# Two mean-aggregation graph layers and a GCN layer with normalization

A Trainium2 kernel in raw Bass, and a series of changes to it. Each change is traced through the code, then its result is given.

The SP queue loads feature tiles, weight blocks and adjacency panels from DRAM; PE multiplies float32r high and low operand parts into PSUM banks, and ACT and DVE read the banks out into SBUF. The first layer's self part is stored to DRAM in blocks, which a loop over 32 `H_BLOCKS` fetches back and adds to the neighbour part before a Relu. The second layer's linear products run as seven block products per weight matrix over rotating PSUM banks, followed by ten MEAN1 tiles over bank pairs and a normalization. A GCN stage then gathers over the out-adjacency, adds the residual `y_scr` and normalizes again. Named semaphores order every reuse of a buffer or bank between the engines and the DMAs.

## The inputs

The reference program's inputs, by name, type and shape:

~~~text
x: float32 [1250, 1024]
src: int32 [20000]
dst: int32 [20000]
L0_gnn_W_self0: float32 [1024, 1024]
L0_gnn_W_neigh0: float32 [1024, 1024]
L0_gnn_b0: float32 [1024]
L0_gnn_W_self1: float32 [1024, 1024]
L0_gnn_W_neigh1: float32 [1024, 1024]
L0_gnn_b1: float32 [1024]
L1_gnn_W: float32 [1024, 1024]
L1_gnn_b: float32 [1024]
~~~

## The kernel

This version passes the check below. Parts that the changes do not touch are left out, as marked.

~~~python
from contextlib import ExitStack
import concourse.bass as bass
from concourse import mybir
P = 128
T = 128
EP = 125
BANK = 512
WINDOW = 48
NO_NODE = 4095
SKIP = 1 << 22
KEY_SHIFT = 2048
EPS = 1e-5
F32 = mybir.dt.float32
F32R = mybir.dt.float32r
I32 = mybir.dt.int32
ACT = mybir.ActivationFunctionType
ALU = mybir.AluOpType
AX_X = mybir.AxisListType.X
def build(nc, x, src, dst, w_self0, w_neigh0, b0, w_self1, w_neigh1, b1, w_gcn, b_gcn, out):
    N, D = x.shape
    E = src.shape[0]
    NT = -(-N // T)
    LAST = N - (NT - 1) * T
    KD = D // P
    EC = E // EP
    GROUPS = NT
    RUN = EC // GROUPS
    HALO = RUN + 2 * WINDOW
    PER = NT * T
    PW = 2 * T
    PANEL = PER * PW
    PSIZE = NT * PW
    CELLS = PER * PER
    PAD_E = E + 2 * WINDOW
    KEY_LOAD, PAIR_KEYS = 1000, 8
    WIDE = 4 * T
    assert D == KD * P and E == EC * EP and EC == GROUPS * RUN and PER * KD == NT * D
    assert N < KEY_SHIFT - 1 and SKIP > CELLS and WIDE == BANK and KD == 8 and NT == 10
    CHUNKS = ((0, 2), (2, 4), (6, 2), (8, 2))
    CHUNKS0 = ((0, 4), (4, 4), (8, 2))
    NEEDS = (3, 7, 9, GROUPS)
    LATE_K = (4, 5, 6, 7, 0, 1, 2, 3)
    BLOCK_ORDER = (6, 4, 5, 7, 0, 1, 2, 3)
    MEAN1_PAIRS = (1, 2, 0, 1, 2, 0, 1, 2, 0, 2)
    N0, S0, GCN = range(3)
    HALF = NT // 2
    KH = KD // 2
    HD = D // 2
    XOP = HALF * KH * 2 * T
    WOP = KH * 2 * HD
    OPS = NT * D
    PRODUCT_BANKS = ((0, 1, 2, 3, 4), (0, 1, 2, 3, 4), (5, 6, 7, 0, 1), (2, 3, 4, 5, 6), (7, 0, 1, 2, 3), (7, 0, 1, 2, 3), (4, 5, 6, 7, 0))
    assert NT == 2 * HALF and KD == 2 * KH and HALF == 5 and XOP + WOP <= OPS and HD == BANK
    with ExitStack() as ctx:
        def sb(name, shape, dt):
            return ctx.enter_context(nc.sbuf_tensor(name, shape, dt))
        def sem(name):
            return ctx.enter_context(nc.semaphore(name))
        def sems(name, n):
            return [sem(f"{name}{i}") for i in range(n)]
        def dram(name, shape, dt=F32):
            return nc.dram_tensor(name, shape, dt, kind="Internal").ap()
# ... lines 63 to 72 left out
        U_AT, WX_AT, R_AT, E_AT, END = (base + n for n in (0, 81920, 163840, 188416, 197120))
        sb("arena", [P, (END - base) // 4], F32)
        def at(name, shape, dt, offset):
            return nc.alloc_sbuf_tensor_at(name, shape, dt, offset=offset)
        u = at("u", [P, 2, NT, 2, HD], F32R, U_AT)
# ... lines 78 to 85 left out
        key = at("key", [P, GROUPS, HALO], F32, E_AT)
        same_eq = at("same_eq", [P, RUN, WINDOW], F32, E_AT + 4480)
        repeat = at("repeat", [P, 4, RUN], F32, E_AT + 7552)
        pairs = at("pairs", [P, EC], F32, E_AT + 7808)
        late = at("late", [P, 2, D], F32, E_AT)
        spare = [at(f"spare{i}", [P, D], F32, U_AT + (i + 1) * 4 * OPS - 4 * D) for i in range(2)]
        w = wx[:, 0:KD * 2 * D].rearrange("p (k h d) -> p k h d", k=KD, h=2)
        xs = wx[:, KD * 2 * D:2 * OPS].rearrange("p (s k j) -> p s k j", s=2, k=KD)
        ones_r = sb("ones_r", [P, P], F32R)
        bias = sb("bias", [P, D], F32)
        ident = sb("ident", [P, P], F32)
        b0r = sb("b0r", [KD, P], F32)
        b0c = sb("b0c", [P, KD], F32)
# ... lines 99 to 117 left out
        rstd = sb("rstd", [P, 2], F32)
        eps = sb("eps", [P, 1], F32)
        scrap_dve = sb("scrap_dve", [P, 1], F32)
        scrap_act = sb("scrap_act", [P, 1], F32)
        ps = ctx.enter_context(nc.psum_tensor("ps", [P, 8, BANK], F32))
        u_flat = u[:, :, :, :, :].rearrange("p a t h d -> p (a t h d)")
        raw_slots = [raw[:, 0, :], raw[:, 1, :], outb[:, 0, :], outb[:, 1, :], late[:, 0, :], late[:, 1, :]]
        E_WORDS = GROUPS * HALO
        EDGES_AT, KEYS_AT = 6 * D, 7 * D + BANK
        e_dst = u_flat[:, EDGES_AT:EDGES_AT + E_WORDS].bitcast(I32).rearrange("p (g c) -> p g c", g=GROUPS)
        e_src = u_flat[:, KEYS_AT:KEYS_AT + E_WORDS].bitcast(I32).rearrange("p (g c) -> p g c", g=GROUPS)
        pad_ids = u_flat[0:1, EDGES_AT:EDGES_AT + 4 * WINDOW].bitcast(I32)
        ZERO_RUN = CELLS // P // 4
# ... lines 131 to 133 left out
        def panels_at(region, first, n):
            return region[:, first:first + n * PSIZE].rearrange("p (n k j) -> p k n j", n=n, k=NT)
        m1_panels = [panels_at(wx, OPS + PSIZE * i, n) for i, n in ((0, 1), (1, 2), (0, 1), (2, 1))]
        XT_AT = KD * 2 * D
# ... lines 138 to 149 left out
        def left_part(features, nodes):
            return ht[:, features * KH:(features + 1) * KH, nodes * HALF * T:(nodes + 1) * HALF * T]
        def by_pair(part):
            return part.rearrange("p k (q j) -> p q k j", j=T)
# ... lines 154 to 157 left out
        def product_bank(g, i, p):
            return (PRODUCT_BANKS[i][p] + g) % 8
        def copied(g, i, p):
            return (bank_copied, HALF * (2 * g + i) + p + 1)
        def summed(g, i, p):
            return (combined, HALF * (5 * g + i - 2) + p + 1)
        def yd_of(t):
            first = OPS + 2 * D * t if t < HALF else 2 * D * (t - HALF)
            return wx[:, first:first + 2 * D].rearrange("p (h d) -> p h d", h=2)
        def quarter(buf, j):
            return buf.rearrange("p a d -> p (a d)")[:, j * BANK:j * BANK + WIDE]
        staged = [quarter(outb[:, :, :], j) for j in range(4)]
        fetched = [quarter(xin[:, :, :], j) for j in range(4)]
        fetched_half = [xin[:, :, :].rearrange("p a d -> p (a d)")[:, j * 2 * T:(j + 1) * 2 * T] for j in range(8)]
        g_out = [buf.rearrange("p (n h j) -> p n h j", h=2, j=T)
                 for buf in (outb[:, 0, :], outb[:, 1, :], raw[:, 0, :], dinv_row[:, :, :].rearrange("p a j -> p (a j)"))]
        def by_tile(ap):
            return ap.rearrange("p (n j) -> p n j", j=T)
        def rows(t):
            return LAST if t == NT - 1 else T
        def pair_bank(i):
            return ps[:, 2 * i:2 * i + 2, :].rearrange("p a b -> p (a b)")
        def acc_pair(q, t):
            if q == N0:
                return t % 2
            if q == GCN:
                return (1, 3, 0)[t % 3]
            return MEAN1_PAIRS[t]
        def acc_index(q, t):
            return {N0: 0, "MEAN1": NT, GCN: 2 * NT}[q] + t
        edges_pad = sem("edges_pad")
        edges_copied = sem("edges_copied")
        edges_in = sem("edges_in")
        pads_set = sem("pads_set")
# ... lines 192 to 207 left out
        same = sem("same")
        batch_ready = sem("batch_ready")
        prescattered = sem("prescattered")
        scattered_in = sems("scattered_in", 4)
        scattered_out = sem("scattered_out")
        x_full = sems("x_full", 2)
        raw_full = sems("raw_full", 6)
        xt_stored = sems("xt_stored", 2)
        xk_full = sems("xk_full", 4)
        xt_full = sems("xt_full", 2)
        m1_full = sems("m1_full", 4)
        p1_full = sems("p1_full", 3)
        m2_full = sems("m2_full", 4)
        s0_stored = sems("s0_stored", 4)
        s0_in = sems("s0_in", 8)
        g_stored = sems("g_stored", 4)
        stored = sems("stored", 2)
        res_full = sems("res_full", 2)
        wt_in = sems("wt_in", 2)
        wt_stored = sems("wt_stored", 2)
        block_in = sems("block_in", 4)
# ... lines 229 to 289 left out
        g_free = sem("g_free")
        s_step = sem("s_step")
        scol_full = sem("scol_full")
        sfac_done = sem("sfac_done")
        r_done = sem("r_done")
        weights = [w_neigh0, w_self0, wt_scr]
        raw_slot, raw_count, loads = {}, {}, [0] * 6
        for l in (N0, S0, GCN):
            for k in range(KD):
                raw_slot[l, k] = 4 + k % 2 if l == GCN else k % 4
                loads[raw_slot[l, k]] += 1
                raw_count[l, k] = loads[raw_slot[l, k]]
        S0_STEPS = [(c, k) for c in range(3) for k in (LATE_K if c == 2 else range(KD))]
        S0_BLOCKS = [(c, d) for c in range(3) for d in BLOCK_ORDER]
        H_BLOCKS = [(c, d) for c in range(4) for d in range(KD)]
        def s0_bank_free(bank):
            return 2 * KD + BLOCK_ORDER.index(bank) + 1
        def h_bank(m):
            return (4 + m) % 6
        def g_bank(m):
            return (0, 1, 2, 3, 6, 7)[m % 6]
        def fetch_slot(m):
            return fetched[m % 4] if m < 2 * KD else fetched_half[m % 8]
        def fetch_free(m):
            return m - 3 if m < 2 * KD else 2 * KD - 3 + m % 8 // 2 if m < 3 * KD else m - 7
        def node_cols(chunk):
            return min(chunk[1] * T, N - chunk[0] * T)
        def xk_count(i):
            return 16 * (i // 4 + 1 + max(0, i // 4 - 2 * KD // 4 + 1))
        def lines(chunk):
            t0, n = chunk
            return slice(t0 * T, (t0 + n) * T)
        def node_rows(t):
            return slice(t * T, min((t + 1) * T, N))
        def s0_used_by(i):
            return (s0_full, KD * (i // KD + 1)) if i % KD == KD - 1 else (s0_used, (KD - 1) * (i // KD) + i % KD + 1)
        def last_use(k):
            return s0_used_by(2 * KD + LATE_K.index(k))
# ... lines 328 to 333 left out
        def _(sp):
            def load_x(t):
                if t >= 2:
                    sp.wait_ge(xt_turned, t - 1)
                sp.dma_start(xin[0:rows(t), t % 2, :], x[node_rows(t), :]).then_inc(x_full[t % 2], 16)
            def load_w(l, k):
                slot = raw_slot[l, k]
                sp.dma_start(raw_slots[slot], weights[l][k * P:(k + 1) * P, :]).then_inc(raw_full[slot], 16)
            def load_panels(table, c, where, full):
                t0, n = CHUNKS[c]
                for i in range(n // 2):
                    p = t0 // 2 + i
                    sp.dma_start(where[:, :, i, :].bitcast(F32), table[p * PANEL:(p + 1) * PANEL, :].rearrange(
                        "(k p j) o -> p k (j o)", p=P, j=PW)).then_inc(full[c], 16)
            def load_tile(t):
                sp.dma_start(g_tile[:, t % 2, :, :].bitcast(F32), xt_scr[t, :, :, :]).then_inc(xt_full[t % 2], 16)
            def load_block(g, r, c):
                i = {(0, 0): (0, 0), (1, 0): (1, 3), (0, 1): (2, 2), (1, 1): (3, 1)}[r, c][g]
                weight = (w_neigh1, w_self1)[g]
                sp.dma_start(blocks[i], weight[r * HD:(r + 1) * HD, c * HD:(c + 1) * HD].rearrange("(k p) j -> p k j", p=P)
                             ).then_inc(block_in[i], 16)
# ... lines 355 to 365 left out
            def load_chunk_1(c):
                if c == 0:
                    sp.wait_ge(*last_use(6))
                elif c == 1:
                    sp.wait_ge(s0_full, 3 * KD)
                else:
                    sp.wait_ge(h_full, KD * (c - 1))
                    sp.wait_ge(dsum_done, sum(n for _, n in CHUNKS[:c - 1]) // 2)
                for b in range(c + 1):
                    sp.wait_ge(scattered_in[b], 16 * RUN * (NEEDS[b] - (NEEDS[b - 1] if b else 0)))
                load_panels(adj_in, c, m1_panels[c], m1_full)
            load_x(0)
            for k in range(4):
                load_w(N0, k)
            load_x(1)
            for k in range(4, KD):
                sp.wait_ge(w_lo_done, k - 3)
                load_w(N0, k)
            sp.dma_start(b0r[:, :], b0.rearrange("(k p) -> k p", p=P)).then_inc(b0_full, 16)
            for t in range(2, NT):
                load_x(t)
            for k in range(4):
                sp.wait_ge(w_lo_done, KD * S0 + k - 3)
                load_w(S0, k)
            for i, (c, k) in enumerate(S0_STEPS):
                t0, n = CHUNKS0[c]
                if i == 2:
                    for row in range(4, KD):
                        sp.wait_ge(w_lo_done, KD * S0 + row - 3)
                        load_w(S0, row)
                if i == 0:
                    sp.wait_ge(acc_full, acc_index(N0, NT - 2) + 1)
                    sp.wait_ge(xt_stored[0], 16 * NT // 2)
                elif i == 2:
                    sp.wait_ge(acc_full, acc_index(N0, NT - 1) + 1)
                    sp.wait_ge(xt_stored[1], 16 * NT // 2)
                elif i >= 4:
# ... lines 403 to 417 left out
            load_chunk_1(1)
            sp.wait_ge(xt_turned, NT)
            for m, (c, d) in enumerate(H_BLOCKS):
                for i in [S0_BLOCKS.index((b, d)) for b in {0: (0,), 1: (0, 1), 2: (1,), 3: (2,)}[c]]:
                    sp.wait_ge(s0_stored[i % 4], 16 * (i // 4 + 1))
                if m >= 4:
                    sp.wait_ge(h_sum, fetch_free(m))
                sp.dma_start(fetch_slot(m)[:, 0:CHUNKS[c][1] * T], s0t_scr[d, :, lines(CHUNKS[c])]).then_inc(s0_in[m % 8], 16)
                if m in (15, 23):
                    load_chunk_1(2 + m // 17)
                if m == 0:
                    load_block(0, 0, 0)
                    sp.dma_start(bias[:, :], b1.rearrange("(a d) -> a d", a=1).broadcast_to([P, D])).then_inc(bias_full, 16)
                if m == 4:
                    sp.wait_ge(batch_ready, GROUPS)
                    load_block(0, 0, 1)
            for j in range(4):
                sp.wait_ge(s0_stored[j], 16 * 6)
            load_block(0, 1, 0)
            sp.wait_ge(h_sum, KD * 4)
            load_block(0, 1, 1)
            for i in range(7):
                store_left(i)
                if i >= 3:
                    sp.wait_ge(right_lo, i + 1)
# ... lines 443 to 455 left out
            for t in range(NT):
                if t < 3:
                    sp.wait_ge(right_lo, 11 if t == 0 else 14)
                else:
                    sp.wait_ge(acc_full, acc_index("MEAN1", t - 3) + 1)
                table = adj_in[t // 2 * PANEL:(t // 2 + 1) * PANEL, :].rearrange("(k p j) o -> p k (j o)", p=P, j=PW)
                sp.dma_start(p1_tile[t].bitcast(F32), table[:, :, t % 2 * T:(t % 2 + 1) * T]).then_inc(p1_full[t % 3], 16)
                if t < 2 or t >= 4:
                    k = t if t < 2 else t - 2
                    if t < 2:
                        sp.wait_ge(right_lo, 12)
                    else:
                        sp.wait_ge(wt_stored[k % 2], 16 * (k // 2))
                    sp.dma_start(late[:, k % 2, :], w_gcn[k * P:(k + 1) * P, :]).then_inc(wt_in[k % 2], 16)
            sp.wait_ge(scattered_out, 16 * EC)
            sp.wait_ge(acc_full, acc_index("MEAN1", NT - 2) + 1)
            load_panels(adj_out, 0, m2_panels[0], m2_full)
            sp.wait_ge(stage_sum, NT)
            sp.dma_start(bias[:, :], b_gcn.rearrange("(a d) -> a d", a=1).broadcast_to([P, D])).then_inc(bias_full, 16)
            for s in range(2):
                sp.wait_ge(wt_stored[s], 16 * KD // 2)
            load_w(GCN, 0)
            load_w(GCN, 1)
            sp.wait_ge(acc_full, acc_index("MEAN1", NT - 1) + 1)
            for c in range(1, 4):
                if c == 3:
# ... lines 482 to 484 left out
                for k in {1: (2, 3), 2: (4, 5), 3: (6,)}[c]:
                    sp.wait_ge(w_lo_done, KD * GCN + k - 1)
                    load_w(GCN, k)
            for t in range(NT):
# ... lines 489 to 493 left out
                if t >= 2:
                    sp.wait_ge(acc_full, acc_index(GCN, t - 2) + 1)
                if t in [t0 for t0, n in CHUNKS[1:]]:
                    c = [t0 for t0, n in CHUNKS].index(t)
# ... lines 498 to 500 left out
                if t == 1:
                    sp.wait_ge(w_lo_done, KD * GCN + 6)
                    load_w(GCN, 7)
                    for j in range(4):
# ... lines 505 to 507 left out
                    for s in range(2):
                        sp.wait_ge(stored[s], 16 * NT // 2)
                        sp.dma_start(xin[:, s, :], y_scr[node_rows(s), :]).then_inc(res_full[s], 16)
                if t >= 2:
                    sp.wait_ge(acc_free, acc_index(GCN, t - 2) + 1)
                    sp.dma_start(xin[0:rows(t), t % 2, :], y_scr[node_rows(t), :]).then_inc(res_full[t % 2], 16)
            sp.wait_ge(stored[0], 16 * NT)
            sp.wait_ge(stored[1], 16 * (NT + 1))
# ... lines 516 to 573 left out
        def _(act):
# ... lines 575 to 618 left out
            def store_s0(i):
                c, d = S0_BLOCKS[i]
                act.wait_ge(s0_free, i + 1)
                act.dma_start(s0t_scr[d, :, lines(CHUNKS0[c])], staged[i % 4][:, 0:CHUNKS0[c][1] * T]).then_inc(s0_stored[i % 4], 16)
            act.wait_ge(b0c_ready, 1)
            for i, (c, d) in enumerate(S0_BLOCKS):
                act.wait_ge(s0_full, i + 1)
                if i == 0:
                    act.wait_ge(w_lo_done, KD * (S0 + 1))
                if i >= 4:
                    act.wait_ge(s0_stored[i % 4], 16 * (i // 4))
                width = CHUNKS0[c][1] * T
                nc.scalar.activation(staged[i % 4][:, 0:width], ps[:, d, 0:width], ACT.Identity, bias=b0c[:, d:d + 1]).then_inc(s0_free, 1)
                store_s0(i)
            def u1_high(half, t0):
                act.wait_ge(product, HALF * (13 + half))
                act.wait_ge(*summed(0, 6, HALF - 1))
                if t0 > 0:
                    act.wait_ge(self_added, NT - 1 + half)
                nc.scalar.activation(u[:, half, t0:t0 + HALF, 0, :], u1[:, t0:t0 + HALF, half * HD:(half + 1) * HD], ACT.Copy
                                     ).then_inc(u1_hi_done, 1)
            def left_high(i):
                if i < 2:
                    act.wait_ge(h_done, KD * 2)
                    act.wait_ge(h_full, KD * 3 + KH if i == 0 else KD * 4)
                else:
                    act.wait_ge(product, HALF * (i - 1))
                    act.wait_ge(left_stored[i % 2], 16 * (i // 2))
                if i in (2, 3, 4, 5):
                    act.wait_ge(left_sum, {2: 3, 3: 2, 4: 1, 5: 4}[i])
                elif i == 6:
                    act.wait_ge(h_done, KD * 4)
                    act.wait_ge(pad_zero, 1)
                nc.scalar.activation(left_op[i % 2][:, :, :, 0, :], lefts[i], ACT.Copy).then_inc(left_hi, 1)
            def right_high(n):
                g, i = n // 7, n % 7
                if n < 2:
                    act.wait_ge(h_full, KD * 3 + KH if n == 0 else KD * 4)
                else:
                    act.wait_ge(product, HALF * (n - 1))
                if i in (0, 1, 5):
                    slot = {0: (0, 0), 1: (1, 3), 5: (3, 1)}[i][g]
                    act.wait_ge(block_in[slot], 16 * (g + 1))
                else:
                    act.wait_ge(right_sum, 4 * g + {2: 2, 3: 3, 4: 1, 6: 4}[i])
                nc.scalar.activation(right_op[n % 2][:, :, 0, :], rights[g][i], ACT.Copy).then_inc(right_hi, 1)
            def keep_first(g, p):
# ... lines 666 to 668 left out
                else:
                    act.wait_ge(left_lo, 7)
                nc.scalar.activation(result[g][:, p, HD:D], ps[:, product_bank(g, 0, p), :], ACT.Copy).then_inc(bank_copied, 1)
            def evict_11(g, p):
                act.wait_ge(product, HALF * (7 * g + 1) + p + 1)
                nc.scalar.activation(result[g][:, p, 0:HD], ps[:, product_bank(g, 0, p), :], ACT.Copy).then_inc(bank_copied, 1)
            for m, (c, d) in enumerate(H_BLOCKS):
                act.wait_ge(h_sum, m + 1)
                t0 = CHUNKS[c][0]
                cell = ht[:, d, t0 * T:t0 * T + node_cols(CHUNKS[c])]
                nc.scalar.activation(cell, cell, ACT.Relu).then_inc(h_done, 1)
                if m == 27:
                    act.wait_ge(dscale_step, 1)
                    nc.scalar.activation(dsqrt[:, :], dsum[:, :], ACT.Sqrt).then_inc(dsqrt_done, 1)
                    left_high(0)
                    right_high(0)
            for n in range(14):
                g, i = n // 7, n % 7
                if n + 1 < 7:
                    left_high(n + 1)
                for p in range(HALF):
                    if i == 0:
# ... lines 691 to 703 left out
            for t in range(NT):
                root(t, t)
                act.wait_ge(norm_done, t + 1)
                act.dma_start(y_scr[node_rows(t), :], outb[0:rows(t), t % 2, :]).then_inc(stored[t % 2], 16)
                if t == 0:
                    act.wait_ge(u1_lo_done, 4)
                nc.scalar.activation(yd_of(t)[:, 0, :], outb[:, t % 2, :], ACT.Copy, scale=dscale[:, t:t + 1]).then_inc(yd_hi_done, 1)
                if 1 <= t <= KD:
                    k = t - 1
                    act.wait_ge(wt_turned, k + 1)
                    nc.scalar.activation(late[:, k % 2, :], pair_bank(3), ACT.Copy).then_inc(wt_copied, 1)
                    act.wait_ge(wt_copied, k + 1)
                    act.dma_start(wt_scr.rearrange("(k p) o -> p k o", p=P)[:, :, k * P:(k + 1) * P],
                                  late[:, k % 2, :].rearrange("p (k o) -> p k o", k=KD)).then_inc(wt_stored[k % 2], 16)
            def store_g(m):
                c, d = H_BLOCKS[m]
# ... lines 720 to 724 left out
            for m, (c, d) in enumerate(H_BLOCKS):
                act.wait_ge(g_full, m + 1)
                if m == 0:
                    act.wait_ge(acc_free, acc_index("MEAN1", NT - 1) + 1)
                    for s in range(2):
                        act.wait_ge(stored[s], 16 * NT // 2)
# ... lines 731 to 742 left out
            for t in range(NT):
                root(t, NT + t)
                s = t % 2
                if t < NT - 1:
                    act.wait_ge(norm_done, NT + t + 1)
                    act.dma_start(out[node_rows(t), :], outb[0:rows(t), s, :]).then_inc(stored[s], 16)
                else:
                    for n in range(2):
                        cols = slice(n * BANK, (n + 1) * BANK)
                        act.wait_ge(norm_done, NT + t + 1 + n)
                        act.dma_start(out[node_rows(t), cols], outb[0:rows(t), s, cols]).then_inc(stored[s], 16)
        @block.vector
        def _(dve):
# ... lines 756 to 817 left out
            def repeats(g):
                STEPS = 9
# ... lines 820 to 907 left out
            def left_low(i):
                dve.wait_ge(left_hi, i + 1)
                nc.vector.tensor_tensor(left_op[i % 2][:, :, :, 1, :], lefts[i], left_op[i % 2][:, :, :, 0, :].bitcast(F32), ALU.subtract
                                        ).then_inc(left_lo, 1)
            def right_low(n):
                dve.wait_ge(right_hi, n + 1)
                nc.vector.tensor_tensor(right_op[n % 2][:, :, 1, :], rights[n // 7][n % 7], right_op[n % 2][:, :, 0, :].bitcast(F32),
                                        ALU.subtract).then_inc(right_lo, 1)
# ... lines 916 to 931 left out
            def right_sums(g, i):
                slots = ((0, 1, 2, 3), (0, 3, 2, 1))[g]
                if i == 0:
                    dve.wait_ge(block_in[slots[0]], 16 * (g + 1))
                    dve.wait_ge(block_in[slots[2]], 16 * (g + 1))
                    nc.vector.tensor_tensor(b12[g], b12[g], b11[g], ALU.subtract).then_inc(right_sum, 1)
                elif i == 1:
                    dve.wait_ge(block_in[slots[3]], 16 * (g + 1))
                    dve.wait_ge(right_sum, 4 * g + 1)
                    if g == 0:
                        dve.wait_ge(h_full, KD * 4)
                    else:
                        dve.wait_ge(left_lo, 7)
                    nc.vector.tensor_tensor(t2[g], b22[g], b12[g], ALU.subtract).then_inc(right_sum, 1)
                elif i == 2:
                    dve.wait_ge(right_sum, 4 * g + 2)
                    dve.wait_ge(right_lo, 7 * g + 1)
                    nc.vector.tensor_tensor(b11[g], t2[g], b11[g], ALU.subtract).then_inc(right_sum, 1)
                else:
                    dve.wait_ge(right_sum, 4 * g + 2)
                    dve.wait_ge(right_lo, 7 * g + 2)
                    nc.vector.tensor_tensor(b21[g], t2[g], b21[g], ALU.subtract).then_inc(right_sum, 1)
            def after_product(g, i, p):
                bank = ps[:, product_bank(g, i, p), :]
                c12, c21, c22 = result[g][:, p, HD:D], result[g][:, HALF + p, 0:HD], result[g][:, HALF + p, HD:D]
                dve.wait_ge(product, HALF * (7 * g + i) + p + 1)
                if i == 2:
                    dve.wait_ge(*copied(g, 0, p))
                    nc.vector.tensor_tensor(c12, bank, c12, ALU.add).then_inc(combined, 1)
                elif i == 3:
                    dve.wait_ge(*summed(g, 2, p))
                    dve.wait_ge(right_lo, 7 * g + 3)
                    dve.wait_ge(right_sum, 4 * g + 4)
                    nc.vector.tensor_tensor(c21, bank, c12, ALU.add).then_inc(combined, 1)
                elif i == 4:
                    dve.wait_ge(*summed(g, 3, p))
                    if g == 0:
                        dve.wait_ge(left_lo, 5)
                    nc.vector.tensor_tensor(c22, bank, c21, ALU.add).then_inc(combined, 1)
                elif i == 5:
                    if g == 1:
                        dve.wait_ge(self_added, p + 1)
                    nc.vector.tensor_tensor(c12, bank, c12, ALU.add).then_inc(combined, 1)
                elif i == 6:
                    if g == 1:
                        dve.wait_ge(self_added, HALF + p + 1)
                    nc.vector.tensor_tensor(c21, c21, bank, ALU.subtract).then_inc(combined, 1)
            def stage_bias(t):
                dve.wait_ge(stage_in[t % 3], 16 * (t // 3 + 1))
                if t == 0:
                    dve.wait_ge(bias_full, 16)
                nc.vector.tensor_tensor(stage[t % 3], stage[t % 3], bias[:, :], ALU.add).then_inc(stage_sum, 1)
            def add_self(t):
                dve.wait_ge(stage_sum, t + 1)
                if t < HALF:
                    dve.wait_ge(*summed(1, 3, t))
                    dve.wait_ge(*copied(1, 1, t))
                else:
                    dve.wait_ge(*summed(1, 4, t - HALF))
                nc.vector.tensor_tensor(s1[:, t, :], s1[:, t, :], stage[t % 3], ALU.add).then_inc(self_added, 1)
            def u1_low(half, t0):
                dve.wait_ge(u1_hi_done, 2 * half + t0 // HALF + 1)
                nc.vector.tensor_tensor(u[:, half, t0:t0 + HALF, 1, :], u1[:, t0:t0 + HALF, half * HD:(half + 1) * HD],
                                        u[:, half, t0:t0 + HALF, 0, :].bitcast(F32), ALU.subtract).then_inc(u1_lo_done, 1)
            for m, (c, d) in enumerate(H_BLOCKS):
# ... lines 997 to 999 left out
                if d == 0:
                    dve.wait_ge(deg_full, c + 1)
                    if c >= 2:
                        dve.wait_ge(dcol_full, c - 1)
                    nc.vector.tensor_scalar(row, ps[:, 6 + c % 2, 0:width], 1.0, None, ALU.max).then_inc(deg_read, 1)
                    dve.wait_ge(deg_read, c + 1)
                    nc.vector.reciprocal(row, row).then_inc(dinv_row_done, 1)
                    dve.wait_ge(dinv_row_done, c + 1)
                cell = ht[:, d, t0 * T:t0 * T + width]
                dve.wait_ge(h_full, m + 1)
                if m == 0:
                    nc.vector.memset(ht[:, :, N:PER], 0.0).then_inc(pad_zero, 1)
                nc.vector.tensor_tensor(cell, ps[:, h_bank(m), 0:width], row, ALU.mult).then_inc(h_free, 1)
                dve.wait_ge(h_free, m + 1)
                dve.wait_ge(s0_in[m % 8], 16 * (m // 8 + 1))
                nc.vector.tensor_tensor(cell, cell, fetch_slot(m)[:, 0:width], ALU.add).then_inc(h_sum, 1)
                if 1 <= d <= n // 2:
                    done = t0 // 2 + d
                    nc.vector.tensor_reduce(dpart[:, :], m1_panels[c][:, :, d - 1, :].bitcast(F32), AX_X, ALU.add).then_inc(dsum_part, 1)
                    dve.wait_ge(dsum_part, done)
                    nc.vector.tensor_tensor(dsum[:, :], dsum[:, :], dpart[:, :], ALU.add).then_inc(dsum_done, 1)
                    dve.wait_ge(dsum_done, done)
                    if done == NT // 2:
                        nc.vector.tensor_scalar(dsum[:, :], dsum[:, :], 1.0, None, ALU.add).then_inc(dscale_step, 1)
                if d == 5:
                    dve.wait_ge(dcol_full, c + 1)
                    nc.vector.tensor_copy(dinv[:, t0:t0 + n], ps[:, 6 + c % 2, 0:n]).then_inc(dcol_read, 1)
                if m == 14:
                    right_sums(0, 0)
                elif m == 27:
                    left_low(0)
                    right_low(0)
            dve.wait_ge(pad_zero, 1)
            for n in range(14):
                g, i = n // 7, n % 7
                if n < 6:
                    left_low(n + 1)
                if n == 13:
                    for t in (8, 9):
                        stage_bias(t)
                        add_self(t)
                        u1_low(0, (t - 8) * HALF)
                for p in range(HALF):
                    if i >= 2:
                        after_product(g, i, p)
                    if p == 0 and n < 13:
                        right_low(n + 1)
                    if n == 0 and p == 1:
# ... lines 1048 to 1076 left out
                    elif n == 11 and p == 3:
                        stage_bias(5)
                    elif n == 12 and p in (1, 2, 3):
                        if p > 1:
                            stage_bias(p + 4)
                        add_self(p + 4)
            for t0 in (0, HALF):
                u1_low(1, t0)
            for t in range(NT):
                s = t % 2
                z = outb[:, s, :]
                dve.wait_ge(acc_full, acc_index("MEAN1", t) + 1)
                if t >= 2:
                    dve.wait_ge(stored[s], 16 * (t // 2))
                else:
                    dve.wait_ge(right_lo, 14)
                if t < HALF:
                    dve.wait_ge(*summed(1, 5, t))
                else:
                    dve.wait_ge(*summed(1, 6, t - HALF))
                nc.vector.scalar_tensor_tensor(z, pair_bank(acc_pair("MEAN1", t))[:, :], dinv[:, t:t + 1], s1[:, t, :],
                                               ALU.mult, ALU.add).then_inc(acc_free, 1)
                dve.wait_ge(acc_free, acc_index("MEAN1", t) + 1)
                for n in range(2):
                    half_stats(s, n)
# ... lines 1102 to 1141 left out
            for t in range(NT):
# ... lines 1143 to 1155 left out
                if t < NT - 1:
                    dve.wait_ge(acc_full, acc_index(GCN, t) + 1)
                    nc.vector.scalar_tensor_tensor(z, pair_bank(acc_pair(GCN, t))[:, :], dscale[:, t:t + 1], rest,
                                                   ALU.mult, ALU.add).then_inc(acc_free, 1)
                    dve.wait_ge(acc_free, acc_index(GCN, t) + 1)
                    for n in range(2):
                        half_stats(s, n)
# ... lines 1163 to 1173 left out
        def _(pe):
            def turn_tile(t):
                pe.wait_ge(x_full[t % 2], 16 * (t // 2 + 1))
                if t >= 1:
                    pe.wait_ge(xt_lo_done, t)
                for k in range(KD):
                    ins = nc.tensor.transpose(ps[:, 4 + k // 4, k % 4 * T:(k % 4 + 1) * T], xin[:, t % 2, k * P:(k + 1) * P], ident[:, :])
                ins.then_inc(xt_turned, 1)
            def turn_weights(c):
                pe.wait_ge(wt_in[c % 2], 16 * (c // 2 + 1))
                if c == 0:
                    pe.wait_ge(*summed(1, 6, 2))
                else:
                    pe.wait_ge(wt_copied, c)
                for k in range(KD):
                    ins = nc.tensor.transpose(pair_bank(3)[:, k * P:(k + 1) * P], late[:, c % 2, k * P:(k + 1) * P], ident[:, :])
                ins.then_inc(wt_turned, 1)
            def pair_free(q, t):
                if q == N0 and t < 2:
                    return
                if q == "MEAN1" and t < 3:
                    pe.wait_ge(*(summed(1, 5, 3), summed(1, 6, 0), summed(1, 6, HALF - 1))[t])
                elif q == "MEAN1":
                    pe.wait_ge(acc_free, acc_index(q, 7 if t == NT - 1 else t - 3) + 1)
                elif q == GCN and t < 3:
                    pe.wait_ge(g_free, 28 + 2 * t)
                elif q == N0:
                    pe.wait_ge(acc_free, acc_index(q, t - 2) + 1)
                else:
                    pe.wait_ge(acc_free, acc_index(q, t - 3) + 1)
            def linear(q, t):
                if q == N0:
                    pe.wait_ge(xt_hi_done, t + 1)
                else:
                    pe.wait_ge(xt_full[t % 2], 16 * (t // 2 + 1))
                left_tile = xs if q == N0 else g_tile
                pair_free(q, t)
                acc = pair_bank(acc_pair(q, t))
                high = [[(k, 0, 0), (k, 1, 0)] for k in range(KD)]
                low = [[(k, 0, 1)] for k in range(KD)]
                lag = 2 if t == 0 else 0
                steps = sum((high[k] + (low[k - lag] if k >= lag else []) for k in range(KD)), []) + sum(low[KD - lag:], [])
                if q == N0 and t == 0:
                    steps[1:3] = steps[2:0:-1]
                if q == GCN and t == NT - 1:
                    for n in range(2):
                        cols = slice(n * BANK, (n + 1) * BANK)
                        for i, (k, left, right) in enumerate(steps):
                            ins = nc.tensor.matmul(acc[:, cols], left_tile[:, t % 2, k, left * T:(left + 1) * T], w_row(q, k, right)[:, cols],
                                                   start=(i == 0), stop=(i == len(steps) - 1))
                        ins.then_inc(half_full, 1)
                    return
                for i, (k, left, right) in enumerate(steps):
                    if q == N0 and t < NT - 1 and i == (16 if t == 0 else 4):
                        turn_tile(t + 1)
                    if q == N0 and t == 2 and i == 16:
                        pe.wait_ge(bad_ready, 1)
                        nc.tensor.matmul(ps[0:1, 6, 0:1], bad[0:EP, 0:1], ones_nt[0:EP, 0:1], start=True, stop=True).then_inc(bad_summed, 1)
                    if t == 0 and left == 0:
                        pe.wait_ge(w_lo_done if right else w_hi_done, KD * q + k + 1)
                    if q == N0 and (k, left) == (0, 1):
                        pe.wait_ge(xt_lo_done, t + 1)
                    for n in range(2):
                        cols = slice(n * BANK, (n + 1) * BANK)
                        ins = nc.tensor.matmul(acc[:, cols], left_tile[:, t % 2, k, left * T:(left + 1) * T], w_row(q, k, right)[:, cols],
                                               start=(i == 0), stop=(i == len(steps) - 1))
                    if i == len(steps) - 1:
                        ins.then_inc(acc_full, 1)
                    elif t == NT - 1 and right == 1 and q == N0:
                        ins.then_inc(w_used, 1)
            def self_turned():
                for i, (c, k) in enumerate(S0_STEPS):
                    n = CHUNKS0[c][1]
                    width = node_cols(CHUNKS0[c])
                    first, final = i % KD == 0, i % KD == KD - 1
                    pe.wait_ge(xk_full[i % 4], xk_count(i))
                    slot = xs_flat[:, i % 4 * 2 * BANK:i % 4 * 2 * BANK + n * 2 * T]
                    if c < 2:
                        where = [slot.rearrange("p (n h j) -> p n h j", h=2, j=T)[:, :, h, :] for h in range(2)]
                        block_of = [by_tile(ps[:, d, 0:width]) for d in range(KD)]
                    else:
                        where = [slot[:, h * n * T:h * n * T + width] for h in range(2)]
                        block_of = [ps[:, d, 0:width] for d in range(KD)]
                    if c == 0:
                        pe.wait_ge(w_lo_done, KD * S0 + k + 1)
                    for j, d in enumerate(BLOCK_ORDER):
                        if first and c > 0:
                            pe.wait_ge(s0_free, KD * (c - 1) + j + 1)
                        elif first and d < 4:
                            pe.wait_ge(acc_free, acc_index(N0, 8 + d // 2) + 1)
                        for left, right in ((0, 0), (0, 1), (1, 0)):
                            ins = nc.tensor.matmul(block_of[d], w[:, k, left, d * P:(d + 1) * P], where[right],
                                                   start=(first and left + right == 0), stop=(final and left == 1))
                        if final:
                            ins.then_inc(s0_full, 1)
                        elif j == KD - 1:
                            ins.then_inc(s0_used, 1)
# ... lines 1271 to 1371 left out
            def gather(exact):
                for c, (t0, n) in enumerate(CHUNKS):
# ... lines 1374 to 1384 left out
                    if c == 0:
                        pe.wait_ge(acc_free, acc_index("MEAN1", 8) + 1)
                        pe.wait_ge(wt_copied, KD)
                        for k in range(NT):
# ... lines 1389 to 1397 left out
                    if c == 0:
                        pe.wait_ge(acc_free, acc_index("MEAN1", 9) + 1)
                    for i in range(n):
                        ins = nc.tensor.matmul(ps[:, 4, t0 + i:t0 + i + 1], sacc[:, i * T:(i + 1) * T], ones_nt[:, 0:1],
                                               start=True, stop=True)
                    ins.then_inc(scol_full, 1)
            pe.wait_ge(ident_ready, 1)
            turn_tile(0)
            for t in range(NT):
                linear(N0, t)
                if t == 4:
                    pe.wait_ge(flag_ready, 2)
                    general = pe.value_load(flag[0:1, 0:1], min_val=0, max_val=1)
                if t == 0:
                    pe.wait_ge(ones_ready, 3)
                    pe.wait_ge(b0_full, 16)
                    nc.tensor.transpose(ps[:, 7, 0:KD], b0r[:, :], ident[0:KD, 0:KD]).then_inc(b0_turned, 1)
            self_turned()
            with pe.If(general > 0):
                mean0(True)
            with pe.Else():
# ... lines 1419 to 1429 left out
_INS = ["x", "src", "dst", "L0_gnn_W_self0", "L0_gnn_W_neigh0", "L0_gnn_b0", "L0_gnn_W_self1", "L0_gnn_W_neigh1", "L0_gnn_b1",
        "L1_gnn_W", "L1_gnn_b"]
def kernel(**inputs):
# ... lines 1433 to 1438 left out
    for name in _INS:
        a = _np.ascontiguousarray(inputs[name])
        arrays[f"in_{name}"] = a
        args.append(nc.dram_tensor(f"in_{name}", a.shape, _mybir.dt.from_np(a.dtype), kind="ExternalInput").ap())
    shape = inputs["x"].shape
    args.append(nc.dram_tensor("out", shape, _mybir.dt.float32, kind="ExternalOutput").ap())
# ... lines 1445 to 1448 left out
~~~

## The check

Each version is built for the chip and then run in the instruction-level simulator with its race detector on. The run must end, and the outputs must be finite and agree with the reference within bounds. A version can fail by a data race (a PSUM bank conflict among them), a semaphore race, a deadlock, NaN or inf, wrong values, a read of memory that it has not written, or a refusal by the build. The simulator fills memory that was never written with NaN and refuses most reads of bytes that still belong to an earlier tile.

## Change 1, to the kernel above

This one passes the check and is taken as given; some later changes start from it.

~~~diff
--- before.py
+++ after.py
@@ -431,9 +431,10 @@
                 if m == 4:
                     sp.wait_ge(batch_ready, GROUPS)
                     load_block(0, 0, 1)
-            for j in range(4):
-                sp.wait_ge(s0_stored[j], 16 * 6)
-            load_block(0, 1, 0)
+                if m == 24:
+                    for j in range(4):
+                        sp.wait_ge(s0_stored[j], 16 * 6)
+                    load_block(0, 1, 0)
             sp.wait_ge(h_sum, KD * 4)
             load_block(0, 1, 1)
             for i in range(7):
@@ -460,13 +461,12 @@
                     sp.wait_ge(acc_full, acc_index("MEAN1", t - 3) + 1)
                 table = adj_in[t // 2 * PANEL:(t // 2 + 1) * PANEL, :].rearrange("(k p j) o -> p k (j o)", p=P, j=PW)
                 sp.dma_start(p1_tile[t].bitcast(F32), table[:, :, t % 2 * T:(t % 2 + 1) * T]).then_inc(p1_full[t % 3], 16)
-                if t < 2 or t >= 4:
-                    k = t if t < 2 else t - 2
+                if t < KD:
                     if t < 2:
                         sp.wait_ge(right_lo, 12)
                     else:
-                        sp.wait_ge(wt_stored[k % 2], 16 * (k // 2))
-                    sp.dma_start(late[:, k % 2, :], w_gcn[k * P:(k + 1) * P, :]).then_inc(wt_in[k % 2], 16)
+                        sp.wait_ge(wt_stored[t % 2], 16 * (t // 2))
+                    sp.dma_start(late[:, t % 2, :], w_gcn[t * P:(t + 1) * P, :]).then_inc(wt_in[t % 2], 16)
             sp.wait_ge(scattered_out, 16 * EC)
             sp.wait_ge(acc_full, acc_index("MEAN1", NT - 2) + 1)
             load_panels(adj_out, 0, m2_panels[0], m2_full)
~~~

## Change 2, on top of change 1

~~~diff
--- before.py
+++ after.py
@@ -168,7 +168,6 @@
             return buf.rearrange("p a d -> p (a d)")[:, j * BANK:j * BANK + WIDE]
         staged = [quarter(outb[:, :, :], j) for j in range(4)]
         fetched = [quarter(xin[:, :, :], j) for j in range(4)]
-        fetched_half = [xin[:, :, :].rearrange("p a d -> p (a d)")[:, j * 2 * T:(j + 1) * 2 * T] for j in range(8)]
         g_out = [buf.rearrange("p (n h j) -> p n h j", h=2, j=T)
                  for buf in (outb[:, 0, :], outb[:, 1, :], raw[:, 0, :], dinv_row[:, :, :].rearrange("p a j -> p (a j)"))]
         def by_tile(ap):
@@ -182,7 +181,7 @@
                 return t % 2
             if q == GCN:
                 return (1, 3, 0)[t % 3]
-            return MEAN1_PAIRS[t]
+            return (2 * NT + t) % 3
         def acc_index(q, t):
             return {N0: 0, "MEAN1": NT, GCN: 2 * NT}[q] + t
         edges_pad = sem("edges_pad")
@@ -219,7 +218,7 @@
         p1_full = sems("p1_full", 3)
         m2_full = sems("m2_full", 4)
         s0_stored = sems("s0_stored", 4)
-        s0_in = sems("s0_in", 8)
+        s0_in = sems("s0_in", 4)
         g_stored = sems("g_stored", 4)
         stored = sems("stored", 2)
         res_full = sems("res_full", 2)
@@ -308,10 +307,6 @@
             return (4 + m) % 6
         def g_bank(m):
             return (0, 1, 2, 3, 6, 7)[m % 6]
-        def fetch_slot(m):
-            return fetched[m % 4] if m < 2 * KD else fetched_half[m % 8]
-        def fetch_free(m):
-            return m - 3 if m < 2 * KD else 2 * KD - 3 + m % 8 // 2 if m < 3 * KD else m - 7
         def node_cols(chunk):
             return min(chunk[1] * T, N - chunk[0] * T)
         def xk_count(i):
@@ -421,9 +416,9 @@
                 for i in [S0_BLOCKS.index((b, d)) for b in {0: (0,), 1: (0, 1), 2: (1,), 3: (2,)}[c]]:
                     sp.wait_ge(s0_stored[i % 4], 16 * (i // 4 + 1))
                 if m >= 4:
-                    sp.wait_ge(h_sum, fetch_free(m))
-                sp.dma_start(fetch_slot(m)[:, 0:CHUNKS[c][1] * T], s0t_scr[d, :, lines(CHUNKS[c])]).then_inc(s0_in[m % 8], 16)
-                if m in (15, 23):
+                    sp.wait_ge(h_sum, m - 3)
+                sp.dma_start(fetched[m % 4][:, 0:CHUNKS[c][1] * T], s0t_scr[d, :, lines(CHUNKS[c])]).then_inc(s0_in[m % 4], 16)
+                if m in (15, 19):
                     load_chunk_1(2 + m // 17)
                 if m == 0:
                     load_block(0, 0, 0)
@@ -680,7 +675,9 @@
                 if m == 27:
                     act.wait_ge(dscale_step, 1)
                     nc.scalar.activation(dsqrt[:, :], dsum[:, :], ACT.Sqrt).then_inc(dsqrt_done, 1)
+                if m == 28:
                     left_high(0)
+                if m == 29:
                     right_high(0)
             for n in range(14):
                 g, i = n // 7, n % 7
@@ -1011,8 +1008,8 @@
                     nc.vector.memset(ht[:, :, N:PER], 0.0).then_inc(pad_zero, 1)
                 nc.vector.tensor_tensor(cell, ps[:, h_bank(m), 0:width], row, ALU.mult).then_inc(h_free, 1)
                 dve.wait_ge(h_free, m + 1)
-                dve.wait_ge(s0_in[m % 8], 16 * (m // 8 + 1))
-                nc.vector.tensor_tensor(cell, cell, fetch_slot(m)[:, 0:width], ALU.add).then_inc(h_sum, 1)
+                dve.wait_ge(s0_in[m % 4], 16 * (m // 4 + 1))
+                nc.vector.tensor_tensor(cell, cell, fetched[m % 4][:, 0:width], ALU.add).then_inc(h_sum, 1)
                 if 1 <= d <= n // 2:
                     done = t0 // 2 + d
                     nc.vector.tensor_reduce(dpart[:, :], m1_panels[c][:, :, d - 1, :].bitcast(F32), AX_X, ALU.add).then_inc(dsum_part, 1)
@@ -1024,21 +1021,17 @@
                 if d == 5:
                     dve.wait_ge(dcol_full, c + 1)
                     nc.vector.tensor_copy(dinv[:, t0:t0 + n], ps[:, 6 + c % 2, 0:n]).then_inc(dcol_read, 1)
-                if m == 14:
+                if m == 26:
                     right_sums(0, 0)
-                elif m == 27:
+                elif m == 29:
                     left_low(0)
+                elif m == 30:
                     right_low(0)
             dve.wait_ge(pad_zero, 1)
             for n in range(14):
                 g, i = n // 7, n % 7
                 if n < 6:
                     left_low(n + 1)
-                if n == 13:
-                    for t in (8, 9):
-                        stage_bias(t)
-                        add_self(t)
-                        u1_low(0, (t - 8) * HALF)
                 for p in range(HALF):
                     if i >= 2:
                         after_product(g, i, p)
@@ -1080,6 +1073,11 @@
                         if p > 1:
                             stage_bias(p + 4)
                         add_self(p + 4)
+                    elif n == 13 and p < 2:
+                        stage_bias(p + 8)
+                        add_self(p + 8)
+                    elif n == 13 and p >= 3:
+                        u1_low(0, (p - 3) * HALF)
             for t0 in (0, HALF):
                 u1_low(1, t0)
             for t in range(NT):
@@ -1192,9 +1190,7 @@
                 if q == N0 and t < 2:
                     return
                 if q == "MEAN1" and t < 3:
-                    pe.wait_ge(*(summed(1, 5, 3), summed(1, 6, 0), summed(1, 6, HALF - 1))[t])
-                elif q == "MEAN1":
-                    pe.wait_ge(acc_free, acc_index(q, 7 if t == NT - 1 else t - 3) + 1)
+                    pe.wait_ge(*summed(1, 6, 0 if t == 0 else HALF - 1))
                 elif q == GCN and t < 3:
                     pe.wait_ge(g_free, 28 + 2 * t)
                 elif q == N0:
~~~

The change returns the S0 fetches to four slots and four `s0_in` semaphores, rotates the MEAN1 bank pairs by three, and moves the first left and right operand steps and the last `add_self` and `u1_low` steps. Two things are to be checked: whether `pair_free` covers the last reader of each MEAN1 pair, and whether the `h_sum`, `left_hi` and `right_hi` waits of ACT and DVE form no cycle.

`(2 * NT + t) % 3` gives pairs 2, 0, 1 and repeats. From tile 3 on, `pair_free` waits for `acc_free` of tile `t - 3`, the last reader of that pair. Ahead of the tiles, `product_bank` puts products 5 and 6 of `g = 1` in banks 0 to 4 and 5, 6, 7, 0, 1. Tile 0 takes banks 4 and 5, which DVE reads at `combined` 45 and 46, and waits for 46. Tiles 1 and 2 take banks 0 to 3 and wait for 50, the final count. Every pair is read before PE overwrites it.

ACT reaches `left_high(0)` with `h_sum` 29 and `right_high(0)` with 30. DVE waits in `left_low(0)` after posting 30 and in `right_low(0)` after posting 31. The other counts ACT needs are behind DVE too: `dscale_step` is posted at `m` = 25, `block_in[0]` was awaited at 26, and `h_full` 28 was passed at 27. No circle forms. At `n == 13`, `add_self(8)` and `add_self(9)` run at `p` 0 and 1, before `after_product` asks for `self_added` 9 and 10 at `p` 3 and 4. The load of chunk 3, now at `m == 19`, keeps all its waits, and `h_full` 16 and `dsum_done` 3 are already behind the `h_sum` 16 that fetch 19 awaits. Each fetch waits for `h_sum` `m - 3`, the add of `m - 4`, so its slot and its `s0_in` count are free.

Verdict: it passes the check.

Result: the version passed the check.

## Change 3, to the kernel above

~~~diff
--- before.py
+++ after.py
@@ -219,7 +219,7 @@
         p1_full = sems("p1_full", 3)
         m2_full = sems("m2_full", 4)
         s0_stored = sems("s0_stored", 4)
-        s0_in = sems("s0_in", 8)
+        s0_in = sems("s0_in", 4)
         g_stored = sems("g_stored", 4)
         stored = sems("stored", 2)
         res_full = sems("res_full", 2)
@@ -422,7 +422,7 @@
                     sp.wait_ge(s0_stored[i % 4], 16 * (i // 4 + 1))
                 if m >= 4:
                     sp.wait_ge(h_sum, fetch_free(m))
-                sp.dma_start(fetch_slot(m)[:, 0:CHUNKS[c][1] * T], s0t_scr[d, :, lines(CHUNKS[c])]).then_inc(s0_in[m % 8], 16)
+                sp.dma_start(fetch_slot(m)[:, 0:CHUNKS[c][1] * T], s0t_scr[d, :, lines(CHUNKS[c])]).then_inc(s0_in[m % 4], 16)
                 if m in (15, 23):
                     load_chunk_1(2 + m // 17)
                 if m == 0:
@@ -1011,7 +1011,7 @@
                     nc.vector.memset(ht[:, :, N:PER], 0.0).then_inc(pad_zero, 1)
                 nc.vector.tensor_tensor(cell, ps[:, h_bank(m), 0:width], row, ALU.mult).then_inc(h_free, 1)
                 dve.wait_ge(h_free, m + 1)
-                dve.wait_ge(s0_in[m % 8], 16 * (m // 8 + 1))
+                dve.wait_ge(s0_in[m % 4], 16 * (m // 4 + 1))
                 nc.vector.tensor_tensor(cell, cell, fetch_slot(m)[:, 0:width], ALU.add).then_inc(h_sum, 1)
                 if 1 <= d <= n // 2:
                     done = t0 // 2 + d
~~~

The change reduces `s0_in` from eight semaphores to four, indexed by `m % 4` in both the SP fetch and the DVE wait, and keeps `fetch_slot` and `fetch_free`. Two things are to be checked: whether a count of `16 * (m // 4 + 1)` on `s0_in[m % 4]` proves that fetch `m` has landed, and whether `fetch_free(m)` covers the last reader of the bytes `fetch_slot(m)` overwrites.

For fetch 13, DVE waits until `s0_in[1]` reaches `16 * (13 // 4 + 1)`, which is 64. The next fetch on that semaphore is 17, and `fetch_free(17)` is 16 - 3 + 0 = 13. DVE posts `h_sum` 13 in step 12, before its wait of step 13. SP's `h_sum` waits for fetches 14 to 16 ask for 11, 12 and 13, so nothing holds fetch 17 back until that wait has passed.

Fetches 13 and 17 can therefore be in flight on one semaphore. The Trainium skill's DMA page says that a DMA's 16 arrives in engine-by-engine steps and that a later DMA can fill an earlier one's count: 48 + 12 + 4 is 64 with fetch 13 incomplete. DVE may then add stale words of `fetched[1]`. This is a semaphore race. Fetch 16 cannot fill fetch 12's count, because `h_sum` 13 follows step 12's wait.

The bytes themselves are guarded. `fetched_half[m % 8]` lies in quarter `m % 8 // 2`, last read at `h_sum` 13 + `m % 8 // 2`; from 24 on, `m - 7` covers reader `m - 8`.

Verdict: it fails with a semaphore race.

Result: the version failed with a semaphore race.

~~~text
SemaphoreRace: DVE (I-3256) waits for semaphore $160 s0_in1 >= 64, which can be met by SP (I-234) (incremented it to 64) and also by SP (I-254) (incremented it to 80): on hardware the wait may pass after either.
~~~

## Change 4, on top of change 1

~~~diff
--- before.py
+++ after.py
@@ -680,7 +680,9 @@
                 if m == 27:
                     act.wait_ge(dscale_step, 1)
                     nc.scalar.activation(dsqrt[:, :], dsum[:, :], ACT.Sqrt).then_inc(dsqrt_done, 1)
+                if m == 28:
                     left_high(0)
+                if m == 29:
                     right_high(0)
             for n in range(14):
                 g, i = n // 7, n % 7
~~~

The change moves ACT's `left_high(0)` from `m == 27` to `m == 28` and its `right_high(0)` to `m == 29`, and leaves the DVE code as it is. Two things are to be checked: whether ACT can reach both calls with the `h_sum` counts DVE has posted before its `left_low(0)` and `right_low(0)` waits, and whether `dsqrt` still follows `dscale_step`.

DVE's loop over `H_BLOCKS` still calls `left_low(0)` and then `right_low(0)` under `elif m == 27:`. By then its add of step 27 has brought `h_sum` to 28. `left_low(0)` opens with `dve.wait_ge(left_hi, i + 1)`, a wait for 1, and the first call that adds to `left_hi` is ACT's `left_high(0)`, now under `if m == 28:`. ACT opens each step with `act.wait_ge(h_sum, m + 1)`, so step 28 needs 29.

The circle closes here. ACT stands at `h_sum` 28 of 29; the 29th increment is the add of DVE's step 28; DVE cannot leave step 27 until `left_hi` goes from 0 to 1; ACT posts that only inside step 28. `right_high(0)` holds a second circle, since it needs `h_sum` 30 while `right_low(0)` waits in step 27, but `left_low(0)` stands in front of it.

`dsqrt` keeps its place behind `act.wait_ge(dscale_step, 1)` at `m == 27`. DVE posts `dscale_step` when `done` is 5, at `m` = 25, so that order holds. The two engines stop for good.

Verdict: it deadlocks.

Result: the version deadlocked.

~~~text
DeadlockException: Deadlock detected!
simulate(): machine quiescent with 9 timeline(s) still parked — deadlock:
  Core 0: DVE waits for ACT, ACT waits for DVE.
  The program has branches, so an instruction said to be still to come may never run.
  Core 0: DVE is stuck at I-3356 (TensorTensor, kernel.py:912): left_hi (Sem183) is 0 and must be >= 1. ACT I-2317 (Activation, kernel.py:652) would add 1, but comes 2 instructions after I-2314, where ACT is stuck; 6 more instructions would add to it.
  Core 0: ACT is stuck at I-2314 (Activation, kernel.py:679): h_sum (Sem234) is 28 and must be >= 29. DVE I-3363 (TensorTensor, kernel.py:1017) would add 1, but comes 4 instructions after I-3356, where DVE is stuck; 3 more instructions would add to it.
[cut]
~~~
